# A change to a kernel

A Trainium2 kernel in raw Bass. Each change is traced through the code before it is run; then its result is given, and at the end why.

## The inputs

From the reference program:

~~~python
kernel_name = 'mk_flamingo_gated_d2_seqx_r4_91c05a'
~~~

The reference program's inputs, by name, type and shape:

~~~text
x: float32 [16, 256, 256]
ctx_1024: float32 [16, 256, 256]
g_xattn: float32 [2]
g_ffn: float32 [2]
L0_xattn_W_q: float32 [256, 1024]
L0_xattn_W_k: float32 [256, 64]
L0_xattn_W_v: float32 [256, 64]
L0_xattn_W_o: float32 [1024, 256]
L0_ffn_U1: float32 [256, 64]
L0_ffn_V1: float32 [64, 1024]
L0_ffn_b1: float32 [1024]
L0_ffn_U2: float32 [1024, 64]
L0_ffn_V2: float32 [64, 256]
L0_ffn_b2: float32 [256]
L1_xattn_Wq: float32 [256, 256]
L1_xattn_bq: float32 [256]
L1_xattn_Wk: float32 [256, 256]
L1_xattn_bk: float32 [256]
L1_xattn_Wv: float32 [256, 256]
L1_xattn_bv: float32 [256]
L1_ffn_w_gate: float32 [1024, 256]
L1_ffn_w_up: float32 [1024, 256]
L1_ffn_w_down: float32 [256, 1024]
~~~

## The kernel

This version passes the check below. Parts that the changes do not touch are left out, as marked.

~~~python
from contextlib import ExitStack
import concourse.bass as bass
from concourse import mybir
F32 = mybir.dt.float32
F32R = mybir.dt.float32r
BF16 = mybir.dt.bfloat16
ALU = mybir.AluOpType
ACT = mybir.ActivationFunctionType
AXX = mybir.AxisListType.X
P = 128
LN_EPS = 1e-5
CLIP = 1e-5
MASKED = -1e30
ROUND = 1.5 * 2.0**23
CREDIT = 64
def nth(n):
    return n + CREDIT
def flamingo(nc, x, ctx, g_xattn, g_ffn, Wq0, Wk0, Wv0, Wo0, U1, V1, b1, U2, V2, b2,
             Wq1, bq1, Wk1, bk1, Wv1, bv1, Wg, Wu, Wd, out):
    NB, SEQ, D = x.shape
    DK = Wk0.shape[1]
    PAIRS = Wq0.shape[1] // (2 * DK)
    FF = V1.shape[1]
    TB = SEQ // P
    KD = D // P
    KF = FF // P
    NT = NB * TB
    assert (SEQ, D, DK, PAIRS) == (256, 256, 64, 8) and NB % 2 == 0
    with ExitStack() as whole:
        def sb(name, shape, dt=F32, scope=whole):
            return scope.enter_context(nc.sbuf_tensor(name, shape, dt))
        def sem(name):
            return whole.enter_context(nc.semaphore(name))
        banks = whole.enter_context(nc.psum_tensor("banks", [P, 8, 512], F32))
        bank = [banks[:, i, :] for i in range(8)]
        x_all = sb("x_all", [P, NT, D])
        ident = sb("ident", [P, P])
        ident16 = sb("ident16", [P, P], BF16)
        gates = sb("gates", [P, 4])
# ... lines 40 to 47 left out
        w_high, w_low = sem("w_high"), sem("w_low")
# ... lines 49 to 57 left out
        wqkH, wqkL = (sb(n, [P, KD, D], F32R) for n in ("wqkH", "wqkL"))
        wv3H, wv3L = (sb(n, [P, KD, D], F32R) for n in ("wv3H", "wv3L"))
        bqT, bkT = sb("bqT", [P, KD]), sb("bkT", [P, KD])
        keyT = sb("keyT", [P, KD])
        rowW, rowC = sb("rowW", [P, D]), sb("rowC", [P, 1])
# ... lines 63 to 69 left out
        u_T, u_qT, u_kT, u_mm, u_vec, u_high, u_low, u_vecs = (sem(n) for n in (
            "u_T", "u_qT", "u_kT", "u_mm", "u_vec", "u_high", "u_low", "u_vecs"))
        const_done, const_bf16 = sem("const_done"), sem("const_bf16")
        CONSTS = 5
# ... lines 74 to 79 left out
        CT = CH // P
        NC = NT // CT
# ... lines 82 to 86 left out
        def chunk_stats(dve, c):
            dve.wait_ge(n_xn, nth(c))
            for t in range(CT):
                dve.bn_stats(fst6[:, t, :], x_all[:, c * CT + t, :])
            dve.drain()
            for t in range(CT):
                i = dve.bn_aggr(fmv[:, t, :], fst6[:, t, :])
            i.then_inc(n_stats, 1)
# ... lines 95 to 107 left out
        acH, acL = (sb(n, [P, 2, KD, SEQ], F32R) for n in ("acH", "acL"))
        mxc, mxn = sb("mxc", [P, TB, D]), sb("mxn", [P, TB, D])
# ... lines 110 to 113 left out
        def load_turned(sp, b, par):
            for dst, src in ((acH, turnedH), (acL, turnedL)):
                sp.dma_start(dst[:, par, :, :].rearrange("p k n -> p (k n)").bitcast(F32),
                             src[bass.ds(b, 1), :, :].rearrange("a p n -> p (a n)")).then_inc(c_in[par], 16)
        def batch_stats(dve, b):
            dve.wait_ge(m_xn, nth(b))
            for t in range(TB):
                dve.bn_stats(mst6[:, t, :], x_all[:, b * TB + t, :])
            dve.drain()
            for t in range(TB):
                i = dve.bn_aggr(mmv[:, t, :], mst6[:, t, :])
            i.then_inc(m_stats, 1)
        def batch_normalise(pool, b):
# ... lines 127 to 160 left out
        splits = [(flat(WkvR), flat(WkvH), flat(WkvL), w_in[0], 32),
# ... lines 162 to 167 left out
        WKV, WQ, WO, SECOND, THIRD = 0, 1, 2, 3, 6
        def high_part(act, i):
            src, high, low, landed, n = splits[i]
            act.wait_ge(landed, n)
            act.activation(high, src, ACT.Copy).then_inc(w_high, 1)
        def low_part(eng, i):
            src, high, low, landed, n = splits[i]
# ... lines 175 to 182 left out
        kv_mm, kv_done, v_mm, v_done = (counted(n) for n in ("kv_mm", "kv_done", "v_mm", "v_done"))
# ... lines 184 to 195 left out
        f_h, f_gelu, f_q, f_qH, f_qL = (counted(n) for n in ("f_h", "f_gelu", "f_q", "f_qH", "f_qL"))
        f_v, f_res = counted("f_v"), counted("f_res")
        second_credits = list(credits)
        credits.clear()
        m_stats, m_eps, m_rstd, m_xc, m_xn, m_bias = (counted(n) for n in (
            "m_stats", "m_eps", "m_rstd", "m_xc", "m_xn", "m_bias"))
        a_xT, a_xTH, a_xTL = (counted(n) for n in ("a_xT", "a_xTH", "a_xTL"))
        a_q, a_qH, a_qL, a_v, a_vb, a_u = (counted(n) for n in ("a_q", "a_qH", "a_qL", "a_v", "a_vb", "a_u"))
        a_s, a_max, a_bias, a_exp, a_inv, a_pT, a_pTs, a_o, a_res = (counted(n) for n in (
            "a_s", "a_max", "a_bias", "a_exp", "a_inv", "a_pT", "a_pTs", "a_o", "a_res"))
        a_row = counted("a_row")
        c_in = [sem("c_in0"), sem("c_in1")]
        c_kept = sem("c_kept")
        t_ones, t_part, t_total, t_mean, t_quant, t_clip, t_turn, t_act, t_dve, t_rnd = (sem(n) for n in (
# ... lines 210 to 229 left out
        vT_sb = sb("vT_sb", [P, SEQ], F32, p1)
        v_sb = sb("v_sb", [P, 2, TB * DK], F32, p1)
# ... lines 232 to 238 left out
        oH, oL = (sb(n, [P, 2, SEQ], F32R, p1) for n in ("oH", "oL"))
        p1.close()
        ternary = [sb(n, [P, KF * D], BF16) for n in ("wgQ", "wuQ", "wdQ")]
# ... lines 242 to 250 stand in the diff
            return isinstance(b0, int) and b0 * QB + r == u
        QB = PAIRS // 2
        NQ = NB * QB
        s_at = {(0, 0): (s_bank[0][:, 0:P], s_bank[0][:, P:BLK]),
                (0, 1): (s_bank[1][:, 0:P], s_bank[2][:, 0:SEQ]),
                (1, 0): (s_bank[0][:, BLK:512], s_bank[2][:, SEQ:512]),
# ... lines 257 to 259 left out
        def loop(eng, step):
            for r in range(-2, 1):
                step(0, r)
            with eng.Fori(0, NB // 2 - 1) as it:
                for r in range(1, 2 * QB + 1):
                    step(it * 2, r)
            for r in range(1, 2 * QB + 1):
                step(NB - 2, r)
        def batch_of(b0, p):
            return b0 + p // QB, (p // QB) % 2, p % QB
        def ahead(b0, r, n):
            b, par, _ = batch_of(b0, r)
# ... lines 272 to 274 left out
        with nc.Block() as block:
            @block.sync
            def _(sp):
# ... lines 278 to 303 left out
                def keep(b):
                    sp.wait_ge(cT_low, nth(b + 1))
                    for dst, src in ((turnedH, cTH), (turnedL, cTL)):
                        sp.dma_start(dst[bass.ds(b, 1), :, :].rearrange("a p n -> p (a n)"),
                                     src[:, :, :].rearrange("p k n -> p (k n)").bitcast(F32)).then_inc(c_kept, 16)
# ... lines 309 to 314 left out
                keep(NB - 1)
                for i, w in enumerate((Wg, Wu, Wd)):
                    sp.wait_ge(w_low, WQ + 1 if i < 2 else THIRD - 1)
                    if i == 1:
                        sp.wait_ge(wo_low, 1)
                    sp.dma_start(raw[:, i, :].rearrange("p (j n) -> p j n", n=w.shape[1]), wq_view(w)).then_inc(w4_in[i], 16)
# ... lines 321 to 326 stand in the diff
                    pool.wait_ge(stats_done, nth(b + 1))
                    pool.sem_inc(pool_goes, 1)
                    pool.tensor_scalar(vare[:, :], meanvar[:, :, 1], LN_EPS, 1.0, ALU.add, ALU.mult).then_inc(var_eps, 1)
                    pool.wait_ge(var_eps, nth(b + 1))
                    pool.tensor_tensor(rstd[:, :], vare[:, :], half[:, 0:TB], ALU.pow).then_inc(rstd_done, 1)
                def layernorm(b):
# ... lines 333 to 335 left out
                    pool.tensor_tensor(xc[:, :, :], x_all[:, bass.ds(b * TB, TB), :],
                                       meanvar[:, :, 0:1].to_broadcast([P, TB, D]), ALU.subtract).then_inc(xc_done, 1)
                    pool.wait_ge(xc_done, nth(b + 1))
                    pool.tensor_tensor(xn[:, :, :], xc[:, :, :], rstd[:, :].unsqueeze(2).to_broadcast([P, TB, D]),
                                       ALU.mult).then_inc(xn_done, 1)
# ... lines 341 to 348 left out
                def quantise(i):
                    pool.wait_ge(t_mean, 3)
                    pool.tensor_scalar(raw[:, i, :], raw[:, i, :], wscale[:, i:i + 1], ROUND, ALU.mult, ALU.add).then_inc(t_quant, 1)
                    pool.wait_ge(t_quant, 2 * i + 1)
                    pool.tensor_scalar(ternary[i][:, :], raw[:, i, :], -ROUND, 1.0, ALU.add, ALU.mult).then_inc(t_quant, 1)
                def bias(c):
# ... lines 355 to 364 left out
                def step(b0, r):
# ... lines 366 to 377 left out
                    nb, _, ok = ahead(b0, r, 2)
# ... lines 379 to 388 left out
                pool.affine_select(out=ident[:, :], in_=ident[:, :], compare_op=ALU.not_equal, fill=1.0,
                                   base=0, pattern=[[-1, P]], channel_multiplier=1).then_inc(const_done, 1)
                pool.affine_select(out=mask[:, P:2 * P], in_=mask[:, P:2 * P], compare_op=ALU.is_ge, fill=MASKED,
                                   base=0, pattern=[[-1, P]], channel_multiplier=1).then_inc(const_done, 1)
                pool.wait_ge(const_done, CONSTS)
# ... lines 394 to 397 left out
                pool.tensor_copy(ident16[:, :], ident[:, :]).then_inc(const_bf16, 1)
# ... lines 399 to 403 left out
                for c in range(NC):
                    if chunk(c + 1) and c > 0:
                        bias(c + 1)
                    if chunk(c + 3):
                        chunk_root(pool, c + 3)
# ... lines 409 to 417 stand in the diff
                    act.wait_ge(xT_mm, nth(b + 1))
                    act.activation(xTH[:, par, :, :], prep_bank[:, :].rearrange("p (k n) -> p k n", k=KD), ACT.Copy).then_inc(xT_high, 1)
                def cT(b):
                    act.wait_ge(cT_mm, nth(b + 1))
                    if not isinstance(b, int) or b > 0:
                        act.wait_ge(c_kept, b * 32)
                    act.activation(cTH[:, :, :], prep_bank[:, :].rearrange("p (k n) -> p k n", k=KD), ACT.Copy).then_inc(cT_high, 1)
                def kv(b, par):
                    act.wait_ge(kv_mm, nth(b + 1))
# ... lines 427 to 436 stand in the diff
                    act.wait_ge(s_mm, nth(u))
                    act.activation(q_sb[:, :, :], prep_bank[:, :].rearrange("p (a n) -> p a n", a=2), ACT.Copy,
                                   scale=DK ** -0.5).then_inc(q_done, 1)
                def exp(b0, p, pr, h):
# ... lines 441 to 443 left out
                    act.activation(probs[:, r, 0:P], probs[:, r, 0:P], ACT.Exp, bias=negmax[:, r, 0:1], scale=-1.0,
                                   accum_out=rowsum[:, r, 0:1])
                    act.activation(probs[:, r, P:BLK], probs[:, r, P:BLK], ACT.Exp, bias=negmax[:, r, 1:2], scale=-1.0,
                                   accum_out=rowsum[:, r, 1:2]).then_inc(exp_done, 1)
                def pT(b0, p, pr):
                    act.wait_ge(pT_mm, nth((b0 * QB + p) * 4 + 2 * pr + 2))
                    act.activation(probsT[:, pr, 1, :], pT_bank[1][:, 0:BLK], ACT.Copy).then_inc(pT_odd, 1)
                def o(b0, p):
                    act.wait_ge(pv_mm, nth(b0 * QB + p + 1))
                    act.activation(oH[:, :, :], o_bank[:, :].rearrange("p (a n) -> p a n", a=2), ACT.Copy).then_inc(o_high, 1)
                def gelu(c, f):
                    act.wait_ge(f_h, nth(KF * c + f + 1))
                    act.activation(fh[:, c % 2 * KF + f, :], h_bank[f % 4][:, :], ACT.Gelu_apprx_tanh, bias=b1T[:, f:f + 1]).then_inc(f_gelu, 1)
# ... lines 457 to 463 left out
                def step(b0, r):
# ... lines 465 to 480 left out
                    if at(b0, r, NQ - 1):
                        chunk_high(0)
                        act.wait_ge(u_mm, 1)
                        act.activation(flat(wqkH), prep_bank[:, :], ACT.Copy).then_inc(u_high, 1)
# ... lines 485 to 498 left out
                        if at(b0, r, NQ - 7 + i - SECOND):
                            high_part(act, i)
                    if at(b0, r, NQ - 2):
# ... lines 502 to 507 stand in the diff
                cT(0)
                xT(0, 0)
                high_part(act, WQ)
                act.wait_ge(gates_in, 32)
                act.activation(gates[:, :], gates[:, :], ACT.Tanh).then_inc(gates_done, 1)
                kv(0, 0)
# ... lines 514 to 516 left out
                act.wait_ge(c_kept, 32 * NB)
                for c in range(NC + 1):
                    if c == 0:
                        chunk_high(1)
                    if chunk(c):
                        for f in range(4):
# ... lines 523 to 528 stand in the diff
                        act.wait_ge(f_q, nth(c))
                        act.activation(fqH[:, :], qq_bank[:, :], ACT.Copy).then_inc(f_qH, 1)
                    if chunk(c + 1):
                        p_high(c + 1)
                    if chunk(c):
                        for f in range(4, KF):
# ... lines 535 to 540 stand in the diff
                    dve.wait_ge(x_in[par], 16 * (b // 2 + 1) if isinstance(b, int) else (b - par) * 8 + 16)
                    dve.wait_ge(xn_done, nth(b))
                    for t in range(TB):
                        dve.bn_stats(stats6[:, t, :], x_all[:, b * TB + t, :])
# ... lines 545 to 548 left out
                def low(sem_high, n, dst, src, high, sem_low):
                    dve.wait_ge(sem_high, nth(n))
                    dve.tensor_tensor(dst, src, high.bitcast(F32), ALU.subtract).then_inc(sem_low, 1)
                def xT(b, par):
                    low(xT_high, b + 1, xTL[:, par, :, :], prep_bank[:, :].rearrange("p (k n) -> p k n", k=KD),
                        xTH[:, par, :, :], xT_low)
                def cT(b):
                    low(cT_high, b + 1, cTL[:, :, :], prep_bank[:, :].rearrange("p (k n) -> p k n", k=KD),
                        cTH[:, :, :], cT_low)
# ... lines 558 to 584 left out
                def add_chunk(c):
                    dve.wait_ge(n_bias, nth(c + 1))
                    for j in range(2):
                        dve.wait_ge(f_v, nth(2 * c + j + 1))
                        dve.scalar_tensor_tensor(out=tiles(c, 2 * j, 2).rearrange("p t d -> p (t d)"), in0=xy_bank[j][:, :],
                                                 scalar=gates[:, 2:3], in1=tiles(c, 2 * j, 2).rearrange("p t d -> p (t d)"),
                                                 op0=ALU.mult, op1=ALU.add).then_inc(f_res, 1)
                def means():
                    dve.wait_ge(t_total, 1)
                    dve.tensor_scalar(wmean[:, :], qq_bank[:, 0:3], 1.0 / (D * FF), CLIP, ALU.mult, ALU.max).then_inc(t_mean, 1)
                    dve.wait_ge(t_mean, 1)
                    dve.reciprocal(wscale[:, :], wmean[:, :]).then_inc(t_mean, 1)
                    dve.tensor_scalar(dmean[:, :], wmean[:, 2:3], gates[:, 3:4], None, ALU.mult).then_inc(t_mean, 1)
                def chunk_low(c):
                    for j in range(KD):
                        dve.wait_ge(f_xTH, nth(KD * c + j + 1))
                        dve.tensor_tensor(fxL[:, j, :], xy_bank[j][:, :], fxH[:, j, :].bitcast(F32), ALU.subtract).then_inc(f_xTL, 1)
                def p_low(c):
                    dve.wait_ge(f_pH, nth(c + 1))
                    dve.tensor_tensor(fps[R:2 * R, c % 2, :], p_bank[R:2 * R, :], fps[R:2 * R, c % 2, :].bitcast(F32),
                                      ALU.subtract).then_inc(f_pL, 1)
                def step(b0, r):
# ... lines 607 to 646 left out
                    if at(b0, r, NQ - 2):
# ... lines 648 to 650 left out
                        dve.tensor_copy(rowC[:, :], prep_bank[:, D + KD:D + KD + 1]).then_inc(u_vecs, 1)
                    if at(b0, r, NQ - 1):
                        chunk_normalise(dve, 1)
                        p_low(0)
                        dve.wait_ge(u_high, 1)
                        dve.tensor_tensor(flat(wqkL), prep_bank[:, :], flat(wqkH).bitcast(F32), ALU.subtract).then_inc(u_low, 1)
                    if at(b0, r, NQ):
                        chunk_low(1)
                    if r % QB == 0 and (not isinstance(b, int) or b >= 1):
# ... lines 660 to 665 stand in the diff
                xT(0, 0)
                low_part(dve, WQ)
                dve.wait_ge(gates_done, 1)
                dve.wait_ge(const_done, CONSTS)
# ... lines 670 to 695 stand in the diff
                    for t in range(TB):
                        i = pe.transpose(prep_bank[:, k * SEQ + t * P:k * SEQ + (t + 1) * P], src[:, t, k * P:(k + 1) * P], ident[:, :])
                    return i
                def xT(b):
                    pe.wait_ge(xn_done, nth(b + 1))
                    pe.wait_ge(cT_low, nth(b + 1))
                    for k in range(KD):
                        i = turn(xn, k)
                    i.then_inc(xT_mm, 1)
                def cT(b, par):
                    pe.wait_ge(ctx_in[par], 16 * (b // 2 + 1) if isinstance(b, int) else (b - par) * 8 + 16)
                    pe.wait_ge(v_done, nth(b))
                    for k in range(KD):
                        i = turn(ctx_sb[:, par, :, :], k)
                    i.then_inc(cT_mm, 1)
                def kv(b):
                    pe.wait_ge(cT_low, nth(b + 1))
                    pe.wait_ge(xT_low, nth(b + 1))
                    n = 0
                    for k in range(KD):
                        for w, c in ((WkvH, cTH), (WkvL, cTH), (WkvH, cTL)):
                            i = pe.matmul(prep_bank[:, 0:SEQ], w[:, k, :], c[:, k, :], start=(n == 0), stop=(n == 3 * KD - 1))
                            n += 1
                    i.then_inc(kv_mm, 1)
# ... lines 720 to 727 stand in the diff
                    b, par, j = batch_of(b0, p)
                    if j == 0:
                        pe.wait_ge(xT_low, nth(b + 1))
                    pe.wait_ge(q_done, nth(u))
                    if isinstance(b0, int) and u == 0:
                        pe.wait_ge(v_done, nth(1))
# ... lines 734 to 737 left out
                    nb, _, ok = ahead(b0, p - 2, 1)
                    if ok:
                        pe.wait_ge((cT_low, xT_low, kv_done, v_done)[(p - 2) % QB], nth(nb + 1))
# ... lines 741 to 749 left out
                def scores(b0, p):
# ... lines 751 to 756 left out
                    for even, odd in (((0, 0), (0, 1)), ((0, 1), (0, 0)), ((1, 0), (1, 1)), ((1, 1), (1, 0))):
                        for h, (pr, t) in enumerate((even, odd)):
                            rows = slice(h * DK, h * DK + DK)
# ... lines 760 to 803 left out
                def turn_chunk(c):
# ... lines 805 to 814 left out
                def down1(c):
# ... lines 816 to 825 left out
                def up1(c, f):
                    if f == 0:
                        pe.wait_ge(f_pL, nth(c + 1))
                    if c == 0 and f == 0:
                        pe.wait_ge(u_low, 1)
                    if KF * c + f >= 4:
                        pe.wait_ge(f_gelu, nth(KF * c + f - 3))
                    cols = slice(f * P, (f + 1) * P)
                    pe.matmul(h_bank[f % 4][:, :], V1H[:, cols], fps[:, c % 2, :], start=True, stop=False)
                    pe.matmul(h_bank[f % 4][:, :], V1L[:, cols], fps[:, c % 2, :], start=False, stop=True).then_inc(f_h, 1)
                def down2(c):
                    pe.wait_ge(f_gelu, nth(KF * (c + 1)))
                    pe.wait_ge(f_qL, nth(c))
# ... lines 839 to 845 stand in the diff
                        i = pe.matmul(qq_bank[rows, :], U2s[:, f, :], fh[:, c % 2 * KF + f, :], start=(f < 2), stop=(f >= KF - 2))
                    i.then_inc(f_q, 1)
                def up2(c):
                    pe.wait_ge(f_qL, nth(c + 1))
                    if chunk(c + 2):
                        pe.wait_ge(f_xTL, nth(KD * (c + 3)))
                    elif c >= 1:
                        pe.wait_ge(f_res, nth(2 * c))
# ... lines 854 to 882 left out
                def fold_weights():
                    pe.wait_ge(u_vecs, 1)
                    for m in range(KD):
                        for j in range(KD):
                            i = pe.matmul(prep_bank[:, m * D:(m + 1) * D], wqT[:, j, m * P:(m + 1) * P], wkT[:, j, :],
                                          start=(j == 0), stop=(j == KD - 1))
                    i.then_inc(u_mm, 1)
# ... lines 890 to 895 stand in the diff
                    if there(b0, r + 1):
                        scores(b0, r + 1)
# ... lines 898 to 925 left out
                    if at(b0, r, NQ - 2):
                        turn_chunk(0)
                    if at(b0, r, NQ - 1):
                        down1(0)
                    if there(b0, r):
# ... lines 931 to 1089 stand in the diff
                            for wp, a in ((w[0], aH), (w[1], aH), (w[0], aL)):
                                i = pe.matmul(dst[:, m * SEQ:(m + 1) * SEQ], wp[:, j, m * P:(m + 1) * P], a[:, j, :],
                                              start=(n == 0), stop=(n == 3 * KD - 1))
                                n += 1
                    i.then_inc(done, 1)
                def by_token(dst, aH, aL, wH, wL, done):
                    for t in range(TB):
                        n = 0
                        for j in range(KD):
                            for a, w in ((aH, wH), (aH, wL), (aL, wH)):
                                i = pe.matmul(dst[:, t * SEQ:(t + 1) * SEQ], a[:, j, t * P:(t + 1) * P], w[:, j, :],
# ... lines 1101 to 1120 stand in the diff
                        i.then_inc(a_pT, 1)
# ... lines 1122 to 1129 stand in the diff
                        pe.wait_ge(a_exp, nth(TB * b))
                        by_token(s_bank3[nxt], aqH, aqL, acH[:, nxt, :, :], acL[:, nxt, :, :], a_s)
                    if inside(b0, k, NB):
                        pe.wait_ge(a_pTs, nth(b + 1))
                        pe.wait_ge(a_vb, nth(b + 1))
                        pe.wait_ge(a_res, nth(TB * b))
                        for t in range(TB):
                            for j in range(TB):
# ... lines 1138 to 1145 stand in the diff
        rnd = sb("rnd", [P, 1], F32, p4)
        warm = sb("warm", [P, 1], F32, p4)
        zst6 = sb("zst6", [P, 6], F32, p4)
# ... lines 1149 to 1172 left out
        with nc.Block() as block:
            @block.gpsimd
            def _(pool):
                def step(i):
# ... lines 1177 to 1214 left out
            def _(act):
# ... lines 1216 to 1218 left out
                def step(i):
                    n = i + 2
                    if tile(n):
                        act.wait_ge(z_xT, nth(n + 1))
                        act.wait_ge(z_u, nth(n - 1))
                        act.activation(zxT[:, n % 2, :, :], xq_bank[:, 0:D].rearrange("p (k n) -> p k n", k=KD), ACT.Copy,
                                       bias=-ROUND).then_inc(z_xTs, 1)
# ... lines 1226 to 1252 left out
            def _(dve):
                def step(i):
# ... lines 1255 to 1379 left out
~~~

## The check

Each version is built for the chip and then run in the instruction-level simulator with its race detector on. The run must end, and the outputs must be finite and agree with the reference within bounds. A version can fail by a data race, a semaphore race, a deadlock, NaN or inf, wrong values, a read of memory that it has not written, or a refusal by the build. The simulator fills memory that was never written with NaN and refuses most reads of bytes that still belong to an earlier tile. The race detector takes semaphore waits and drains, with what follows from them, as order. Queue order serves between TensorE's matmuls and transposes, except in the row-tile case below; on another engine it does not order a compute instruction's write after an earlier compute instruction's read, whatever the distance. It also counts as data races, when nothing orders them, two engines on one PSUM bank and 32-partition quadrant, reads included; two matmuls from different row tiles of one tiling mode into one bank and quadrant; and two Pool instructions in which different Q7 cores both read or both write the same 16 partitions, the cores being counted from each operand's start partition. A wait on an engine's compute instruction covers its earlier compute instructions. Most reads of SBUF or PSUM bytes last written under another tensor's name are refused, padding included.

## Change 1, to the kernel above

~~~diff
--- before.py
+++ after.py
@@ -242,9 +242,40 @@
         p2 = ExitStack()
         fh = sb("fh", [P, 2 * KF, CH], F32, p2)
         fqH, fqL = (sb(n, [P, CH], F32R, p2) for n in ("fqH", "fqL"))
-        p2.close()
         prep_bank, s_bank, pT_bank, o_bank, wo_bank = bank[0], bank[1:4], bank[4:6], bank[6], bank[7]
         xy_bank, p_bank, h_bank, qq_bank = bank[1:3], bank[3], (bank[0], bank[4], bank[5], bank[6]), bank[7]
+        def inside(c0, k, n):
+            return not isinstance(c0, int) or 0 <= c0 + k < n
+        def done_before(c0, k):
+            return isinstance(c0, int) and c0 + k == 0
+        p3 = ExitStack()
+        SCALE = float(D) ** -0.5
+        axH, axL = (sb(n, [P, 2, KD, SEQ], F32R, p3) for n in ("axH", "axL"))
+        aqH, aqL = (sb(n, [P, KD, SEQ], F32R, p3) for n in ("aqH", "aqL"))
+        au = sb("au", [P, 2, TB], F32, p3)
+        ausc = sb("ausc", [P, 2, TB], F32, p3)
+        anm = sb("anm", [P, TB], F32, p3)
+        adot = sb("adot", [P, TB, D], F32, p3)
+        av = sb("av", [P, TB, D], F32, p3)
+        aneg = sb("aneg", [P, TB], F32, p3)
+        abias = sb("abias", [P, TB], F32, p3)
+        asum = sb("asum", [P, TB], F32, p3)
+        ainv = sb("ainv", [P, TB], F32, p3)
+        ap_ = sb("ap", [P, TB, SEQ], F32, p3)
+        apT = sb("apT", [P, TB, SEQ], F32, p3)
+        xT_b, q_b, v_b, pT_b, o_b = bank[0:5]
+        s_bank3 = bank[6:8]
+        def loop3(eng, step):
+            step(0, 0)
+            with eng.Fori(0, (NB - 4) // 4) as it:
+                for k in range(1, 5):
+                    step(it * 4, k)
+            for k in range(1, 5):
+                step(NB - 4, k)
+        def halves(t):
+            return t[:, :].rearrange("p (k n) -> p k n", k=2)
+        p3.close()
+        p2.close()
         def chunk(c):
             return 0 <= c < NC
         def at(b0, r, u):
@@ -321,6 +352,11 @@
                 sp.wait_ge(c_kept, 32 * NB)
                 load_turned(sp, 0, 0)
                 load_turned(sp, 1, 1)
+                with sp.Fori(1, NB // 2) as it:
+                    sp.wait_ge(a_s, nth(it * 2 - 1))
+                    load_turned(sp, it * 2, 0)
+                    sp.wait_ge(a_s, nth(it * 2))
+                    load_turned(sp, it * 2 + 1, 1)
             @block.gpsimd
             def _(pool):
                 def root(b):
@@ -409,9 +445,15 @@
                     if c == 0:
                         for s in later_credits:
                             pool.sem_inc(s, CREDIT)
-                    if 5 <= c <= 7:
-                        quantise(c - 5)
-                batch_normalise(pool, 0)
+                    if 6 <= c <= 7:
+                        batch_normalise(pool, c - 6)
+                    if c in (4, 5, 7):
+                        quantise((4, 5, 7).index(c))
+                batch_normalise(pool, 2)
+                def step3(b0, k):
+                    if inside(b0, k + 3, NB):
+                        batch_normalise(pool, b0 + k + 3)
+                loop3(pool, step3)
             @block.scalar
             def _(act):
                 def xT(b, par):
@@ -427,10 +469,11 @@
                     for h in range(2):
                         act.activation(k_sb[h * DK:(h + 1) * DK, par, :], prep_bank[0:DK, 0:SEQ], ACT.Copy)
                     act.wait_ge(v_mm, nth(b))
-                    act.activation(vT_sb[DK:P, :], prep_bank[DK:P, 0:SEQ], ACT.Copy).then_inc(kv_done, 1)
+                    act.activation(vT_sb[:, :], prep_bank[:, 0:SEQ], ACT.Copy).then_inc(kv_done, 1)
                 def v(b, par):
                     act.wait_ge(v_mm, nth(b + 1))
-                    act.activation(v_sb[:, par, :], prep_bank[:, SEQ:SEQ + TB * DK], ACT.Copy).then_inc(v_done, 1)
+                    act.activation(v_sb[:, par, :].rearrange("p (t n) -> p t n", t=TB),
+                                   prep_bank[:, SEQ:2 * SEQ].rearrange("p (t n) -> p t n", t=TB)[:, :, DK:P], ACT.Copy).then_inc(v_done, 1)
                 def q(b0, p):
                     u = b0 * QB + p
                     act.wait_ge(q_mm, nth(u + 1))
@@ -502,6 +545,21 @@
                         act.activation(gelu_warm[:, :], gates[:, 0:1], ACT.Gelu_apprx_tanh)
                     if at(b0, r, NQ - 1):
                         p_high(0)
+                def x3(b, par):
+                    act.wait_ge(a_xT, nth(b + 1))
+                    act.activation(axH[:, par, :, :], halves(xT_b), ACT.Copy).then_inc(a_xTH, 1)
+                def q3(b):
+                    act.wait_ge(a_q, nth(b + 1))
+                    for m in range(KD):
+                        act.activation(aqH[:, m, :], q_b[:, m * SEQ:(m + 1) * SEQ], ACT.Identity, bias=keyT[:, m:m + 1]).then_inc(a_qH, 1)
+                def exp3(b, par):
+                    act.wait_ge(a_bias, nth(b + 1))
+                    for t in range(TB):
+                        act.activation(ap_[:, t, :], s_bank3[par][:, t * SEQ:(t + 1) * SEQ], ACT.Exp, bias=abias[:, t:t + 1],
+                                       scale=SCALE, accum_out=asum[:, t:t + 1]).then_inc(a_exp, 1)
+                    act.wait_ge(a_v, nth(b + 1))
+                    act.wait_ge(a_o, nth(TB * b))
+                    act.activation(av[:, :, :], halves(v_b), ACT.Identity, scale=gates[:, 1:2]).then_inc(a_vb, 1)
                 act.dma_start(gates[:, 0:2], g_xattn.partition_broadcast(P)).then_inc(gates_in, 16)
                 act.dma_start(gates[:, 2:4], g_ffn.partition_broadcast(P)).then_inc(gates_in, 16)
                 high_part(act, WKV)
@@ -523,6 +581,8 @@
                             gelu(c, f)
                     if c > 0 and chunk(c + 1):
                         chunk_high(c + 1)
+                    if c == NC - 1:
+                        x3(0, 0)
                     if 1 <= c <= 3:
                         magnitudes(act, c - 1, ternary[c - 1])
                     if chunk(c - 1):
@@ -535,6 +595,22 @@
                             gelu(c, f)
                     if c == 4:
                         high_part(act, THIRD)
+                act.wait_ge(u_vecs, 1)
+                x3(1, 1)
+                q3(0)
+                exp3(0, 0)
+                def step3(b0, k):
+                    b, par = b0 + k, k % 2
+                    if inside(b0, k + 2, NB):
+                        x3(b + 2, par)
+                    if inside(b0, k + 1, NB):
+                        q3(b + 1)
+                    if inside(b0, k, NB):
+                        act.wait_ge(a_pT, nth(b + 1))
+                        act.activation(apT[:, :, :], halves(pT_b), ACT.Copy).then_inc(a_pTs, 1)
+                    if inside(b0, k + 1, NB):
+                        exp3(b + 1, 1 - par)
+                loop3(act, step3)
             @block.vector
             def _(dve):
                 def stats(b, par):
@@ -660,6 +736,32 @@
                         residual(b - 1)
                     if some and r % QB == 2:
                         stats(second, spar)
+                def q_low3(b):
+                    for m in range(KD):
+                        dve.wait_ge(a_qH, nth(KD * b + KD))
+                        dve.scalar_tensor_tensor(out=aqL[:, m, :], in0=q_b[:, m * SEQ:(m + 1) * SEQ], scalar=keyT[:, m:m + 1],
+                                                 in1=aqH[:, m, :].bitcast(F32), op0=ALU.add, op1=ALU.subtract).then_inc(a_qL, 1)
+                def x_low3(b, par):
+                    low(a_xTH, b + 1, axL[:, par, :, :], halves(xT_b), axH[:, par, :, :], a_xTL)
+                def maxima(b, par):
+                    dve.wait_ge(a_s, nth(b + 1))
+                    dve.tensor_reduce(aneg[:, :], halves(s_bank3[par]), AXX, ALU.max, negate=True).then_inc(a_max, 1)
+                    dve.wait_ge(a_row, nth(2 * (b + 1)))
+                    dve.wait_ge(a_max, nth(2 * b + 1))
+                    dve.tensor_tensor(anm[:, :], aneg[:, :], au[:, par, :], ALU.subtract).then_inc(a_max, 1)
+                    dve.wait_ge(a_max, nth(2 * (b + 1)))
+                    dve.scalar_tensor_tensor(out=abias[:, :], in0=anm[:, :], scalar=SCALE, in1=ausc[:, par, :],
+                                             op0=ALU.mult, op1=ALU.add).then_inc(a_bias, 1)
+                def row_products(b, par):
+                    dve.wait_ge(m_xn, nth(b + 1))
+                    dve.wait_ge(a_u, nth(TB * b))
+                    for t in range(TB):
+                        dve.scalar_tensor_tensor(out=adot[:, t, :], in0=mxn[:, t, :], scalar=1.0, in1=rowW[:, :], op0=ALU.mult,
+                                                 op1=ALU.mult, accum_out=au[:, par, t:t + 1]).then_inc(a_u, 1)
+                    dve.wait_ge(a_u, nth(TB * (b + 1)))
+                    dve.tensor_scalar(au[:, par, :], au[:, par, :], rowC[:, 0:1], None, ALU.add).then_inc(a_row, 1)
+                    dve.wait_ge(a_row, nth(2 * b + 1))
+                    dve.tensor_scalar(ausc[:, par, :], au[:, par, :], SCALE, None, ALU.mult).then_inc(a_row, 1)
                 stats(0, 0)
                 low_part(dve, WKV)
                 cT(0)
@@ -670,26 +772,67 @@
                 loop(dve, step)
                 dve.wait_ge(x_done, nth(NB))
                 chunk_stats(dve, 2)
-                for c in range(NC + 2):
+                for c in range(NC + 1):
+                    if c == 4:
+                        means()
                     if chunk(c - 2):
                         add_chunk(c - 2)
-                    if c == 5:
-                        means()
+                    if c > 0 and chunk(c + 1):
+                        chunk_low(c + 1)
+                    if c == 0:
+                        p_low(1)
+                    if c == NC - 1:
+                        x_low3(0, 0)
                     if chunk(c + 2):
                         chunk_normalise(dve, c + 2)
-                    if c > 0 and chunk(c + 1):
-                        chunk_low(c + 1)
-                    if chunk(c + 3):
-                        chunk_stats(dve, c + 3)
                     if chunk(c - 1):
                         dve.wait_ge(f_qH, nth(c))
                         dve.tensor_tensor(fqL[:, :], qq_bank[:, :], fqH[:, :].bitcast(F32), ALU.subtract).then_inc(f_qL, 1)
-                    if chunk(c + 1):
+                    if c > 0 and chunk(c + 1):
                         p_low(c + 1)
+                    if chunk(c + 3):
+                        chunk_stats(dve, c + 3)
                     if c == 4:
                         low_part(dve, THIRD)
-                    if c == 6:
+                    if c == 5:
                         batch_stats(dve, 0)
+                        dve.wait_ge(u_vecs, 1)
+                    if 6 <= c <= 7:
+                        row_products(c - 6, c % 2)
+                        batch_stats(dve, c - 5)
+                q_low3(0)
+                x_low3(1, 1)
+                add_chunk(NC - 1)
+                maxima(0, 0)
+                row_products(2, 0)
+                def step3(b0, k):
+                    b, par = b0 + k, k % 2
+                    if inside(b0, k + 3, NB):
+                        batch_stats(dve, b + 3)
+                    if inside(b0, k - 1, NB):
+                        dve.wait_ge(m_bias, nth(b))
+                        dve.wait_ge(a_o, nth(TB * b))
+                        dve.wait_ge(a_inv, nth(b))
+                        for t in range(TB):
+                            dve.scalar_tensor_tensor(out=x_all[:, (b - 1) * TB + t, :], in0=o_b[:, t * D:(t + 1) * D], scalar=ainv[:, t:t + 1],
+                                                     in1=x_all[:, (b - 1) * TB + t, :], op0=ALU.mult, op1=ALU.add).then_inc(a_res, 1)
+                    if inside(b0, k, NB):
+                        dve.wait_ge(a_exp, nth(TB * (b + 1)))
+                        dve.wait_ge(a_res, nth(TB * b))
+                        dve.reciprocal(ainv[:, :], asum[:, :]).then_inc(a_inv, 1)
+                    if inside(b0, k + 1, NB):
+                        q_low3(b + 1)
+                    if inside(b0, k + 2, NB):
+                        x_low3(b + 2, par)
+                    if inside(b0, k + 1, NB):
+                        maxima(b + 1, 1 - par)
+                    if isinstance(b0, int) and b0 > 0 and k <= 3:
+                        w = ternary[k - 1]
+                        dve.wait_ge(t_quant, 2 * k)
+                        dve.tensor_scalar(w[:, :], w[:, :], -1.0, 1.0, ALU.max, ALU.min).then_inc(t_clip, 1)
+                    if inside(b0, k + 3, NB):
+                        row_products(b + 3, 1 - par)
+                loop3(dve, step3)
             @block.tensor
             def _(pe):
                 def turn(src, k):
@@ -720,8 +863,7 @@
                 def v(b):
                     pe.wait_ge(kv_done, nth(b + 1))
                     for t in range(TB):
-                        i = pe.matmul(prep_bank[:, SEQ + t * DK:SEQ + (t + 1) * DK], vT_sb[DK:P, t * P:(t + 1) * P],
-                                      ident[DK:P, DK:P], start=True, stop=True)
+                        i = pe.transpose(prep_bank[:, SEQ + t * P:SEQ + (t + 1) * P], vT_sb[:, t * P:(t + 1) * P], ident[:, :])
                     i.then_inc(v_mm, 1)
                 def q(b0, p):
                     u = b0 * QB + p
@@ -839,7 +981,7 @@
                     if c == 0:
                         pe.wait_ge(x_done, nth(NB))
                         pe.wait_ge(w2_in[3], 48)
-                    if c == 4:
+                    if c == 3:
                         pe.wait_ge(t_mean, 1)
                     for f in range(KF):
                         rows = slice((f % 2) * R, (f % 2) * R + R)
@@ -890,6 +1032,7 @@
                 def total():
                     pe.wait_ge(t_ones, 1)
                     pe.wait_ge(t_part, 3)
+                    pe.wait_ge(f_qL, nth(3))
                     pe.matmul(qq_bank[:, 0:3], ones[:, :], part[:, :], start=True, stop=True).then_inc(t_total, 1)
                 def step(b0, r):
                     nb, npar, ok = ahead(b0, r, 1)
@@ -931,159 +1074,12 @@
                         values(b0, r)
                     if at(b0, r, NQ - 1):
                         turn_chunk(1)
-                pe.wait_ge(const_done, CONSTS)
-                cT(0, 0)
-                xT(0)
-                pe.wait_ge(w_low, WKV + 1)
-                kv(0)
-                v(0)
-                pe.wait_ge(w_low, WQ + 1)
-                loop(pe, step)
-                for c in range(NC + 1):
-                    if chunk(c):
-                        for f in range(4):
-                            up1(c, f)
-                    if c > 0 and chunk(c + 1):
-                        turn_chunk(c + 1)
-                    if chunk(c - 1):
-                        down2(c - 1)
-                    if chunk(c + 1):
-                        down1(c + 1)
-                    if chunk(c):
-                        for f in range(4, KF):
-                            up1(c, f)
-                    if chunk(c - 1):
-                        up2(c - 1)
-                    if c == 4:
-                        total()
-        def inside(c0, k, n):
-            return not isinstance(c0, int) or 0 <= c0 + k < n
-        def done_before(c0, k):
-            return isinstance(c0, int) and c0 + k == 0
-        p3 = ExitStack()
-        SCALE = float(D) ** -0.5
-        axH, axL = (sb(n, [P, 2, KD, SEQ], F32R, p3) for n in ("axH", "axL"))
-        aqH, aqL = (sb(n, [P, KD, SEQ], F32R, p3) for n in ("aqH", "aqL"))
-        au = sb("au", [P, 2, TB], F32, p3)
-        ausc = sb("ausc", [P, 2, TB], F32, p3)
-        anm = sb("anm", [P, TB], F32, p3)
-        adot = sb("adot", [P, TB, D], F32, p3)
-        av = sb("av", [P, TB, D], F32, p3)
-        aneg = sb("aneg", [P, TB], F32, p3)
-        abias = sb("abias", [P, TB], F32, p3)
-        asum = sb("asum", [P, TB], F32, p3)
-        ainv = sb("ainv", [P, TB], F32, p3)
-        ap_ = sb("ap", [P, TB, SEQ], F32, p3)
-        apT = sb("apT", [P, TB, SEQ], F32, p3)
-        xT_b, q_b, v_b, pT_b, o_b = bank[0:5]
-        s_bank3 = bank[6:8]
-        def loop3(eng, step):
-            for k in range(-3, 1):
-                step(0, k)
-            with eng.Fori(0, (NB - 4) // 4) as it:
-                for k in range(1, 5):
-                    step(it * 4, k)
-            for k in range(1, 5):
-                step(NB - 4, k)
-        def halves(t):
-            return t[:, :].rearrange("p (k n) -> p k n", k=2)
-        with nc.Block() as block:
-            @block.sync
-            def _(sp):
-                with sp.Fori(1, NB // 2) as it:
-                    sp.wait_ge(a_s, nth(it * 2 - 1))
-                    load_turned(sp, it * 2, 0)
-                    sp.wait_ge(a_s, nth(it * 2))
-                    load_turned(sp, it * 2 + 1, 1)
-            @block.gpsimd
-            def _(pool):
-                def step(b0, k):
-                    if inside(b0, k + 3, NB) and not done_before(b0, k + 3):
-                        batch_normalise(pool, b0 + k + 3)
-                loop3(pool, step)
-            @block.scalar
-            def _(act):
-                def step(b0, k):
-                    b, par = b0 + k, k % 2
-                    if inside(b0, k + 2, NB):
-                        act.wait_ge(a_xT, nth(b + 3))
-                        act.activation(axH[:, par, :, :], halves(xT_b), ACT.Copy).then_inc(a_xTH, 1)
-                    if inside(b0, k + 1, NB):
-                        act.wait_ge(a_q, nth(b + 2))
-                        for m in range(KD):
-                            act.activation(aqH[:, m, :], q_b[:, m * SEQ:(m + 1) * SEQ], ACT.Identity, bias=keyT[:, m:m + 1]).then_inc(a_qH, 1)
-                    if inside(b0, k, NB):
-                        act.wait_ge(a_pT, nth(b + 1))
-                        act.activation(apT[:, :, :], halves(pT_b), ACT.Copy).then_inc(a_pTs, 1)
-                    if inside(b0, k + 1, NB):
-                        act.wait_ge(a_bias, nth(b + 2))
-                        for t in range(TB):
-                            act.activation(ap_[:, t, :], s_bank3[1 - par][:, t * SEQ:(t + 1) * SEQ], ACT.Exp, bias=abias[:, t:t + 1],
-                                           scale=SCALE, accum_out=asum[:, t:t + 1]).then_inc(a_exp, 1)
-                        act.wait_ge(a_v, nth(b + 2))
-                        act.wait_ge(a_o, nth(TB * (b + 1)))
-                        act.activation(av[:, :, :], halves(v_b), ACT.Identity, scale=gates[:, 1:2]).then_inc(a_vb, 1)
-                loop3(act, step)
-            @block.vector
-            def _(dve):
-                def low(dst, src, high, done):
-                    dve.tensor_tensor(dst, src, high.bitcast(F32), ALU.subtract).then_inc(done, 1)
-                def low_biased(n, sem_high, dst, src, bias, high, done):
-                    for m in range(KD):
-                        dve.wait_ge(sem_high, nth(n + KD))
-                        dve.scalar_tensor_tensor(out=dst[:, m, :], in0=src[:, m * SEQ:(m + 1) * SEQ], scalar=bias[:, m:m + 1],
-                                                 in1=high[:, m, :].bitcast(F32), op0=ALU.add, op1=ALU.subtract).then_inc(done, 1)
-                def step(b0, k):
-                    b, par = b0 + k, k % 2
-                    if inside(b0, k + 3, NB) and not done_before(b0, k + 3):
-                        batch_stats(dve, b + 3)
-                    if inside(b0, k - 1, NB):
-                        dve.wait_ge(m_bias, nth(b))
-                        dve.wait_ge(a_o, nth(TB * b))
-                        dve.wait_ge(a_inv, nth(b))
-                        for t in range(TB):
-                            dve.scalar_tensor_tensor(out=x_all[:, (b - 1) * TB + t, :], in0=o_b[:, t * D:(t + 1) * D], scalar=ainv[:, t:t + 1],
-                                                     in1=x_all[:, (b - 1) * TB + t, :], op0=ALU.mult, op1=ALU.add).then_inc(a_res, 1)
-                    if inside(b0, k, NB):
-                        dve.wait_ge(a_exp, nth(TB * (b + 1)))
-                        dve.wait_ge(a_res, nth(TB * b))
-                        dve.reciprocal(ainv[:, :], asum[:, :]).then_inc(a_inv, 1)
-                    if inside(b0, k + 1, NB):
-                        low_biased(KD * (b + 1), a_qH, aqL, q_b, keyT, aqH, a_qL)
-                    if inside(b0, k + 2, NB):
-                        dve.wait_ge(a_xTH, nth(b + 3))
-                        low(axL[:, par, :, :], halves(xT_b), axH[:, par, :, :], a_xTL)
-                    if inside(b0, k + 1, NB):
-                        dve.wait_ge(a_s, nth(b + 2))
-                        dve.tensor_reduce(aneg[:, :], halves(s_bank3[1 - par]), AXX, ALU.max, negate=True).then_inc(a_max, 1)
-                        dve.wait_ge(a_row, nth(2 * (b + 2)))
-                        dve.wait_ge(a_max, nth(2 * (b + 1) + 1))
-                        dve.tensor_tensor(anm[:, :], aneg[:, :], au[:, 1 - par, :], ALU.subtract).then_inc(a_max, 1)
-                        dve.wait_ge(a_max, nth(2 * (b + 2)))
-                        dve.scalar_tensor_tensor(out=abias[:, :], in0=anm[:, :], scalar=SCALE, in1=ausc[:, 1 - par, :],
-                                                 op0=ALU.mult, op1=ALU.add).then_inc(a_bias, 1)
-                    if isinstance(b0, int) and b0 > 0 and k <= 3:
-                        w = ternary[k - 1]
-                        dve.tensor_scalar(w[:, :], w[:, :], -1.0, 1.0, ALU.max, ALU.min).then_inc(t_clip, 1)
-                    if inside(b0, k + 3, NB):
-                        dve.wait_ge(m_xn, nth(b + 4))
-                        dve.wait_ge(a_u, nth(TB * (b + 3)))
-                        for t in range(TB):
-                            dve.scalar_tensor_tensor(out=adot[:, t, :], in0=mxn[:, t, :], scalar=1.0, in1=rowW[:, :], op0=ALU.mult,
-                                                     op1=ALU.mult, accum_out=au[:, 1 - par, t:t + 1]).then_inc(a_u, 1)
-                        dve.wait_ge(a_u, nth(TB * (b + 4)))
-                        dve.tensor_scalar(au[:, 1 - par, :], au[:, 1 - par, :], rowC[:, 0:1], None, ALU.add).then_inc(a_row, 1)
-                        dve.wait_ge(a_row, nth(2 * (b + 3) + 1))
-                        dve.tensor_scalar(ausc[:, 1 - par, :], au[:, 1 - par, :], SCALE, None, ALU.mult).then_inc(a_row, 1)
-                loop3(dve, step)
-            @block.tensor
-            def _(pe):
-                def turn(dst, src):
+                def turn3(dst, src):
                     for j in range(KD):
                         for t in range(TB):
                             i = pe.transpose(dst[:, j * SEQ + t * P:j * SEQ + (t + 1) * P], src[:, t, j * P:(j + 1) * P], ident[:, :])
                     return i
-                def rows(dst, w, aH, aL, done):
+                def rows3(dst, w, aH, aL, done):
                     for m in range(KD):
                         n = 0
                         for j in range(KD):
@@ -1101,20 +1097,60 @@
                                               start=(n == 0), stop=(n == 3 * KD - 1))
                                 n += 1
                     i.then_inc(done, 1)
-                def step(b0, k):
+                pe.wait_ge(const_done, CONSTS)
+                cT(0, 0)
+                xT(0)
+                pe.wait_ge(w_low, WKV + 1)
+                kv(0)
+                v(0)
+                pe.wait_ge(w_low, WQ + 1)
+                loop(pe, step)
+                for c in range(NC + 1):
+                    if chunk(c):
+                        for f in range(4):
+                            up1(c, f)
+                    if c > 0 and chunk(c + 1):
+                        turn_chunk(c + 1)
+                    if c == NC - 1:
+                        pe.wait_ge(m_xn, nth(1))
+                        turn3(xT_b, mxn).then_inc(a_xT, 1)
+                    if chunk(c - 1):
+                        down2(c - 1)
+                    if chunk(c + 1):
+                        down1(c + 1)
+                    if chunk(c):
+                        for f in range(4, KF):
+                            up1(c, f)
+                    if c == 3:
+                        total()
+                    if 0 < c < NC:
+                        up2(c - 1)
+                pe.wait_ge(m_xn, nth(2))
+                pe.wait_ge(a_xTL, nth(1))
+                turn3(xT_b, mxn).then_inc(a_xT, 1)
+                rows3(q_b, (wqkH, wqkL), axH[:, 0, :, :], axL[:, 0, :, :], a_q)
+                up2(NC - 1)
+                pe.wait_ge(c_in[0], 32)
+                pe.wait_ge(w_low, len(splits) - 1)
+                by_token(v_b, acH[:, 0, :, :], acL[:, 0, :, :], wv3H, wv3L, a_v)
+                pe.wait_ge(a_qL, nth(KD))
+                by_token(s_bank3[0], aqH, aqL, acH[:, 0, :, :], acL[:, 0, :, :], a_s)
+                def step3(b0, k):
                     b, par = b0 + k, k % 2
                     nxt = 1 - par
                     if inside(b0, k + 2, NB):
                         pe.wait_ge(m_xn, nth(b + 3))
                         pe.wait_ge(a_xTL, nth(b + 2))
-                        turn(xT_b, mxn).then_inc(a_xT, 1)
+                        turn3(xT_b, mxn).then_inc(a_xT, 1)
                     if inside(b0, k + 1, NB):
                         pe.wait_ge(a_xTL, nth(b + 2))
                         pe.wait_ge(a_qL, nth(KD * (b + 1)))
-                        rows(q_b, (wqkH, wqkL), axH[:, nxt, :, :], axL[:, nxt, :, :], a_q)
+                        rows3(q_b, (wqkH, wqkL), axH[:, nxt, :, :], axL[:, nxt, :, :], a_q)
                     if inside(b0, k, NB):
                         pe.wait_ge(a_exp, nth(TB * (b + 1)))
                         pe.wait_ge(a_pTs, nth(b))
+                        if done_before(b0, k):
+                            pe.wait_ge(f_res, nth(2 * NC))
                         for j in range(TB):
                             for t in range(TB):
                                 i = pe.transpose(pT_b[:, j * SEQ + t * P:j * SEQ + (t + 1) * P], ap_[:, t, j * P:(j + 1) * P], ident[:, :])
@@ -1122,8 +1158,6 @@
                     if inside(b0, k + 1, NB):
                         pe.wait_ge(c_in[nxt], 32 * ((b + 1) // 2 + 1) if isinstance(b, int) else (b0 + 1 + k - nxt) * 16 + 32)
                         pe.wait_ge(a_vb, nth(b + 1))
-                        if isinstance(b0, int) and b0 + k == -1:
-                            pe.wait_ge(w_low, len(splits) - 1)
                         by_token(v_b, acH[:, nxt, :, :], acL[:, nxt, :, :], wv3H, wv3L, a_v)
                     if inside(b0, k + 1, NB):
                         pe.wait_ge(a_qL, nth(KD * (b + 2)))
@@ -1138,8 +1172,7 @@
                                 i = pe.matmul(o_b[:, t * D:(t + 1) * D], apT[:, j, t * P:(t + 1) * P], av[:, j, :],
                                               start=(j == 0), stop=(j == TB - 1))
                             i.then_inc(a_o, 1)
-                loop3(pe, step)
-        p3.close()
+                loop3(pe, step3)
         p4 = ExitStack()
         WgT, WuT = (sb(n, [P, KD, FF], BF16, p4) for n in ("WgT", "WuT"))
         WdT = sb("WdT", [P, KF, D], BF16, p4)
~~~

### Trace

1. Hunks in order.
- Setup: `p2.close()` moves below the p3 allocations. `axH` to `apT`, the aliases `xT_b, q_b, v_b, pT_b, o_b = bank[0:5]` and `s_bank3 = bank[6:8]`, and `loop3` (prologue now only k=0) are defined before the first Block.
- sync: the `load_turned` loop is appended to the first Block.
- gpsimd: `batch_normalise(0)` and `(1)` run at c=6 and 7, quantise at c=4, 5, 7, then `batch_normalise(2)` and `step3`.
- vector: phase 3 helpers; `means` at c=4; the loop is one trip shorter; `x_low3(0,0)` at c==NC-1; `row_products` and `batch_stats` at c=6, 7.
- tensor: `v` becomes `pe.transpose`; the t_mean wait is at c==3; `total` waits on f_qL and runs at c=3; `turn3(xT_b, mxn)` runs at c==NC-1; the last `up2` follows `rows3`. The second Block is removed.

2. Sizes. `quantise` at c=7 inside `for c in range(NC)` and `tiles(c, 2*j, 2)` for two j suit NC=8, CT=4, CH=512; this is an inference, since the defining line of CH is left out. What follows needs only c=NC-1, which is a valid chunk for any NC.

3. `v` rewrite. `vT_sb` is now written in all 128 partitions by one ACTIVATE before `kv_done`, and `pe.transpose` reads [128,128] against `ident` after `kv_done`. Output columns SEQ+t*P reach 511, which fits the 2 KiB bank at fp32. ACT reads columns DK:P of each block, the V rows turned. Values and extents agree with the old slice, and the next `kv` rewrites `vT_sb` after `v_mm` nth(b). This part holds.

4. Means chain, is there a cycle? PE c=3: `total` waits t_part 3 and f_qL nth(3). ACT issues `magnitudes` at c=1..3. DVE at c=3 makes f_qL 3 from f_qH 3, which follows `down2(2)` at PE c=3, ahead of `total`. DVE `means` at c=4 waits t_total. `down2(3)` at PE c=4 waits t_mean 1. No cycle appears in the printed lines.

5. Space. p2 and p3 now coexist. p3 is about 20 KiB per partition (axH/axL 8, aqH/aqL 4, four 2 KiB tiles, small ones). The total cannot be formed, as many allocations are left out.

6. Bank map. `h_bank` is `(bank[0], bank[4], bank[5], bank[6])` and `xT_b` is `bank[0]`, so `h_bank[0]` and `xT_b` are one bank. With the Blocks merged, the end-of-Block barrier that stood between their uses is gone. What replaces it?

7. PE at c=7 issues `up1(7,0)` to `up1(7,3)`. `up1(7,0)` writes `h_bank[0]` and raises f_h. The strongest wait among the four is in `up1(7,3)`: `f_gelu >= nth(KF*7+3-3)`, that is nth(7*KF), the last gelu of chunk 6. gelu(7,0) would be count 7*KF+1.
`turn_chunk(8)` is skipped because chunk(8) is false. Next come `pe.wait_ge(m_xn, nth(1))` and `turn3(xT_b, mxn)`, four transposes filling bank 0.

8. Could m_xn 1 imply that gelu(7,0) has read bank 0? m_xn 1 comes from Pool's `batch_normalise(0)` at c=6, fed by `batch_stats(0)` at DVE c=5. gelu(7,0) needs `up1(7,0)`, which waits f_pL nth(8), raised by `p_low(7)` at DVE c=6, after `batch_stats(0)` in DVE's program. So the DVE producer cannot depend on that gelu. The body of `batch_normalise` is left out, but it normalises batch 0 for Pool's c=6 trip; no printed line ties it to chunk 7's gelu. PE itself has no f_gelu wait between `up1(7,0)` and `turn3`.

9. Consequence: ACT's `act.activation(fh[...], h_bank[f % 4][:, :], ACT.Gelu_apprx_tanh ...)` for f=0 reads bank 0, all quadrants, while PE may write it. The Trainium skill's PSUM page says a TensorE write and a ScalarE read on one bank and quadrant must be kept apart by semaphores; the hardware does not arbitrate. The transposes may also replace h(7,0) before its gelu.

10. The reverse direction. ACT `x3(0,0)` comes after gelu(7,0..3), and DVE `x_low3(0,0)` reads `halves(xT_b)` after a_xTH. If KF exceeds 4, as `range(4, KF)` suggests, `up1(7,4)` writes bank 0 after waiting only f_gelu nth(7*KF+1). `down2(6)` between them prints f_gelu nth(7*KF) and f_qL nth(6). The printed waits include neither a_xTH nor a_xTL, so a second collision is open there.

11. `rows3(q_b, ...)` after the loop writes bank 1, which is `xy_bank[0]`. `up2(6)` ran at PE c=7; its reader `add_chunk(6)` is at DVE c=8. PE's printed waits before `rows3` are m_xn 2, a_xTL 1 (DVE c=7) and a_xT's own queue. f_res nth(14) is asked only by `up2(7)`, which comes after `rows3`. So DVE's read of bank 1 is also unordered against this write on the printed lines.

12. Other places. `by_token(v_b)` on bank 2 waits c_in and w_low; it follows `up2(7)` in PE order, which wrote the same bank, while `add_chunk(7)` reads it on DVE. Before the store into `s_bank3[0]` (bank 6), a_qL nth(KD) is raised by `q_low3(0)`, which precedes `add_chunk(NC-1)` on DVE, so a_qL does not cover it either; for bank 2 no printed wait on f_res stands before `by_token`. By contrast `o_b` and `pT_b` wait f_res nth(2*NC) under `done_before`.

13. Weighing. No build refusal or certain deadlock follows from the printed lines. Bank 0 at c=NC-1 is met first: a PE write after a PE write with an ACT read unguarded between them, on every schedule that the semaphores allow. The forecast is a data race on PSUM bank 0, with banks 1 and 2 following the same pattern.

Verdict before the run: it fails with a data race (chance of passing: 4 in 100).

### Result

The version failed with a data race.

~~~text
PsumBankConflict: PSUM bank conflict (core 0): Activation READ(banks) and the earlier PE WRITE(banks) both use PSUM bank 0, partitions 0-31, and nothing orders them: the earlier instruction is PE instruction #3961 and engine Activation is only synchronized with PE instructions through #3951.
Prior Instruction I-5248 :  PE Matmult out=[dt.float32@banks_set+384:[[4096, 128], [1, 128]]] in=[dt.float32@ident_set:[[128, 128], [1, 128]], dt.float32@mxn_set+384:[[512, 128], [1, 128]]] start_tensor_calc=True stop_tensor_calc=True is_transpose=True tile_size=(128, 128) tile_position=(0, 0)  update:S[a_xT]++1
Current Instruction I-1632 : ACT Activation wait:S[f_h]>=121 out=[dt.float32@fh_set+4096:[[8192, 128], [1, 512]]] in=[dt.float32@banks_set:[[4096, 128], [1, 512]], dt.float32@b1T_set:[[8, 128], [1, 1]], 1, 0] func=ActivationFunctionType.Gelu_apprx_tanh  update:S[f_gelu]++1
~~~

## Trying a fix

Steps 7 to 9 found this: f_h>=121 is CREDIT 64 plus 57, so KF is 8 and gelu(7,0) reads bank 0; the PE write at +384 is the last transpose of `turn3(xT_b, mxn)`. The aliases need banks already free; steps 10 to 12 need the same.

~~~diff
--- before.py
+++ after.py
@@ -264,5 +264,5 @@
         ap_ = sb("ap", [P, TB, SEQ], F32, p3)
         apT = sb("apT", [P, TB, SEQ], F32, p3)
-        xT_b, q_b, v_b, pT_b, o_b = bank[0:5]
+        q_b, pT_b, o_b, xT_b, v_b = bank[0:5]
         s_bank3 = bank[6:8]
         def loop3(eng, step):
~~~

Bank 3 is free once `up1(7, 0)` has waited for f_pL. Banks 0 and 4 are free after `down2(7)` waits for all gelus, so `up2(NC - 1)` no longer overwrites q. Banks 1 and 2 are first reused after f_res nth(2*NC). All five stay distinct and no wait is added, so no deadlock arises from the patch. The main risk is another fault of the merged Blocks, in SBUF reuse or left-out lines. Chance of passing: 76 in 100.

The patched version passed the check.

The pass confirms that the new bank map leaves no reported conflict, and the patched version was not run on a chip. It cures the fault: it adds no wait and keeps the merged Block and the early `turn3(xT_b, mxn)`. It gives up no printed overlap. The run did not test the moves of `q_b`, `v_b`, `pT_b` and `o_b` one by one. `s_bank3` needs no mending.

## Why change 1 failed

The deciding rule stands in the message and in the Trainium skill's PSUM page: two engines on one bank and quadrant need a semaphore between them. In the kernel before, every phase 3 use of these banks stood in the second Block, behind the Block boundary.

A chip would be harmed: the hardware does not arbitrate, and the transposes can replace h(7,0) before its gelu reads it (not run).

The trace in hindsight. Steps 6 to 9 decided it: the same bank, pair and missing f_gelu wait as the message. Step 8 is false where it says that PE has no f_gelu wait between `up1(7,0)` and `turn3`: `up1(7,1)` to `up1(7,3)` wait f_gelu nth(54) to nth(56), as step 7 has it. None of them covers gelu(7,0), which is count 57, so its conclusion stands. Step 11 is false where it says "PE's printed waits before `rows3` are m_xn 2, a_xTL 1": `down2(7)`, after `up2(6)`, also waits f_gelu nth(64) and f_qL nth(7). Neither covers `add_chunk(6)` at DVE c=8, so its doubt stands. Step 12 is false where it says that for bank 2 no printed wait on f_res stands before `by_token`: `up2(7)`, ahead of it, waits f_res nth(14). That covers `add_chunk(6)` and not `add_chunk(7)`, so its doubt about bank 2 stands. Its bank 6 is no fault, since the gelus read that bank and `down2(7)` has waited f_gelu nth(64).

Step 11 puts `up2(7)` after `rows3`, but the trace missed that `up2(7)` therefore likely overwrites `q_b` in bank 1, since `add_chunk` reads both `xy_bank`s; the body of `up2` is left out and no run showed it. The conflicts that steps 10 to 12 raise on banks 0, 1 and 2 are gone in the patched version, through the new banks. Step 2's inferred NC=8 agrees with 121 = 64 + 57. Steps 2, 5 and 8 lean on left-out lines.

To carry over. When two Blocks are merged, list the PSUM banks each old phase used under other names, and for each first write by the later phase check that semaphore waits, with what follows from them, order it after the last use of the bank by another engine in the earlier phase. Where the phases interleave, check also that no remaining write of the earlier phase falls between a write of the later phase and its last reader.
